# Hand-synchronised raw kernel for a macaron block: sorted top-2 expert FFN, causal attention, and a second expert FFN

A Trainium2 kernel in raw Bass, reviewed for correctness before it was run.

## The reference

~~~python
import numpy as np
import jax
import jax.numpy as jnp
def _softmax(x, axis=-1):
    return jax.nn.softmax(x, axis=axis)
def _gelu(x):
    return jax.nn.gelu(x, approximate=True)
def _silu(x):
    return jax.nn.silu(x)
def _sigmoid(x):
    return jax.nn.sigmoid(x)
def _layernorm(x, axis=-1, eps=1e-05):
    m = jnp.mean(x, axis=axis, keepdims=True)
    v = jnp.var(x, axis=axis, keepdims=True)
    return (x - m) / jnp.sqrt(v + eps)
def _scatter_add(tgt, idx, src, axis=0):
    return tgt.at[idx].add(src)
def _segment_sum(src, seg, n):
    return jax.ops.segment_sum(src, seg, n)
kernel_name = 'mk_macaron_d1_jaxref_r8_60652c'
def setup_inputs(seed: int=0):
    np.random.seed(seed)
    _w = jnp.asarray
    def _L0_attn_setup():
        import jax, jax.numpy as jnp
        import numpy as np
        B, S, D = (4, 256, 128)
        key = jax.random.key(seed)
        k1, k2, k3, k4 = jax.random.split(key, 4)
        x = jax.random.normal(k1, (B, S, D), dtype=jnp.float32)
        Qw = jax.random.normal(k2, (D, D), dtype=jnp.float32) / 40
        Kw = jax.random.normal(k3, (D, D), dtype=jnp.float32) / 40
        Vw = jax.random.normal(k4, (D, D), dtype=jnp.float32) / 40
        return {'x': x, 'Qw': Qw, 'Kw': Kw, 'Vw': Vw}
    _L0_attn_in = _L0_attn_setup()
    def _L0_ffn_setup():
        import jax, jax.numpy as jnp
        import numpy as np
        B, S, D, H, E = (2, 256, 128, 512, 8)
        key = jax.random.key(seed)
        k0, k1, k2, k3 = jax.random.split(key, 4)
        x = jax.random.normal(k0, (B, S, D), dtype=jnp.float32)
        router_w = jax.random.normal(k1, (E, D), dtype=jnp.float32) * 0.02
        w1 = jax.random.normal(k2, (E, D, H), dtype=jnp.float32) * 0.02
        w2 = jax.random.normal(k3, (E, H, D), dtype=jnp.float32) * 0.02
        return {'x': x, 'router_w': router_w, 'w1': w1, 'w2': w2}
    _L0_ffn_in = _L0_ffn_setup()
    _d = {'L0_attn_x': _L0_attn_in['x'], 'L0_attn_Qw': _L0_attn_in['Qw'], 'L0_attn_Kw': _L0_attn_in['Kw'], 'L0_attn_Vw': _L0_attn_in['Vw'], 'L0_ffn_router_w': _L0_ffn_in['router_w'], 'L0_ffn_w1': _L0_ffn_in['w1'], 'L0_ffn_w2': _L0_ffn_in['w2']}
    _x0 = _d['L0_attn_x']
    _d['L0_attn_x'] = jax.random.normal(jax.random.fold_in(jax.random.key(seed), 1), (4, 512, 128), dtype=_x0.dtype)
    del _x0
    return _d
def reference(L0_attn_x, L0_attn_Qw, L0_attn_Kw, L0_attn_Vw, L0_ffn_router_w, L0_ffn_w1, L0_ffn_w2):
    def _L0_attn_ref(x, Qw, Kw, Vw):
        import jax, jax.numpy as jnp
        import numpy as np
        B, S, D = (4, 256, 128)
        Q = x @ Qw
        K = x @ Kw
        V = x @ Vw
        d = x.shape[-1]
        S_len = x.shape[-2]
        mask = jnp.where(jnp.tril(jnp.ones((S_len, S_len), dtype=x.dtype)) == 0, -jnp.inf, 0.0).astype(x.dtype)
        scores = jnp.einsum('bqd,bkd->bqk', Q, K) / jnp.sqrt(jnp.asarray(d, x.dtype))
        scores = scores + mask
        attn = jax.nn.softmax(scores, axis=-1)
        return jnp.einsum('bqk,bkd->bqd', attn, V)
    def _L0_ffn_ref(x, router_w, w1, w2):
        import jax, jax.numpy as jnp
        import numpy as np
        B, S, D, H, E = (2, 256, 128, 512, 8)
        b, s, d = x.shape
        e = router_w.shape[0]
        xf = x.reshape(-1, d)
        probs = jax.nn.softmax(xf @ router_w.T, axis=-1)
        topv, topi = jax.lax.top_k(probs, 2)
        topv = topv / (topv.sum(axis=-1, keepdims=True) + 1e-09)
        cw = (jax.nn.one_hot(topi, e, dtype=xf.dtype) * topv[..., None]).sum(axis=1)
        h = jax.nn.gelu(jnp.einsum('td,edh->teh', xf, w1), approximate=False)
        y = jnp.einsum('teh,ehd->ted', h, w2)
        out = jnp.einsum('te,ted->td', cw, y)
        return out.reshape(b, s, d)
    x = L0_attn_x
    x = x + 0.5 * _L0_ffn_ref(_layernorm(x, axis=-1), L0_ffn_router_w, L0_ffn_w1, L0_ffn_w2)
    x = x + _L0_attn_ref(_layernorm(x, axis=-1), L0_attn_Qw, L0_attn_Kw, L0_attn_Vw)
    x = x + 0.5 * _L0_ffn_ref(_layernorm(x, axis=-1), L0_ffn_router_w, L0_ffn_w1, L0_ffn_w2)
    return x
_drawn_inputs = setup_inputs
def setup_inputs(seed=0):
    import zlib
    import numpy as np
    out = dict(_drawn_inputs(seed))
    spreads = {}
    factors = {'L0_attn_Qw': 8.0, 'L0_attn_Kw': 8.0}
    for name, (base, spread) in spreads.items():
        noise = np.random.default_rng([zlib.crc32(name.encode()), seed]).standard_normal(out[name].shape)
        drawn = base * np.exp(spread * noise) if base else spread * noise
        out[name] = jnp.asarray(drawn.astype(out[name].dtype))
    for name, factor in factors.items():
        out[name] = (out[name] * factor).astype(out[name].dtype)
    return out
~~~

## The kernel

A first version; none has passed the check yet.

The kernel computes half an MoE FFN, causal attention and another half MoE FFN over 2048 tokens in two groups of eight tiles. Instead of running every expert on every token, it ranks tokens by chosen expert with small matmuls, scatters them into 128-row slots padded per expert, and runs 23 blocks per group through a four-stage pipeline with the expert's weights picked by register offset. Weights and activations are split into high and low float32r parts, so that three fast matmuls come close to fp32. The five engines are ordered only by explicit semaphores, and each expert phase is a short prologue, a runtime loop unrolled by four, and an epilogue.

~~~python
from contextlib import ExitStack
import concourse.bass as bass
from concourse import mybir
F32 = mybir.dt.float32
F32R = mybir.dt.float32r
BF16 = mybir.dt.bfloat16
I32 = mybir.dt.int32
ALU = mybir.AluOpType
ACT = mybir.ActivationFunctionType
AX = mybir.AxisListType.X
P = 128
D = 128
H = 512
E = 8
TOP = 2
BATCH, SEQ = 4, 512
TILES = BATCH * SEQ // P
GROUPS = 2
GT = TILES // GROUPS
HALF = GT // 2
HC = H // P
MAX_BLOCKS = (GT * P * TOP + (P - 1) * E) // P
LAG = 3
UNROLL = 4
LOOPS = (MAX_BLOCKS - LAG) // UNROLL
assert LOOPS * UNROLL + LAG == MAX_BLOCKS
LN_EPS = 1e-5
TOPK_EPS = 1e-9
SCORE_SCALE = float(D) ** -0.5
MASKED = -3.0e38
RSQRT_MAGIC = float(0x5F3759DF)
NEWTON_STEPS = 3
def macaron(nc, x, q_w, k_w, v_w, router_w, w1, w2, out):
    with ExitStack() as ctx:
        def sb(name, shape, dt=F32):
            return ctx.enter_context(nc.sbuf_tensor(name, shape, dt))
        def sem(name):
            return ctx.enter_context(nc.semaphore(name))
        slots_in = [nc.dram_tensor(f"slots_in{g}", (MAX_BLOCKS * P, D), F32).ap() for g in range(GROUPS)]
        slots_out = [nc.dram_tensor(f"slots_out{g}", (MAX_BLOCKS * P, D), F32).ap() for g in range(GROUPS)]
        w1_raw, w2_raw = sb("w1_raw", [P, E, H]), sb("w2_raw", [P, E, HC, D])
        w1_hi, w1_lo = sb("w1_hi", [P, E * H], F32R), sb("w1_lo", [P, E * H], F32R)
        w2_hi, w2_lo = sb("w2_hi", [P, E * H], F32R), sb("w2_lo", [P, E * H], F32R)
        qw, kw, vw = sb("qw", [P, D]), sb("kw", [P, D]), sb("vw", [P, D])
        router_rows, router_T = sb("router_rows", [E, D]), sb("router_T", [P, E])
        ident, ident16 = sb("ident", [P, P]), sb("ident16", [P, P], BF16)
        before16 = sb("before16", [P, P], BF16)
        ones16 = sb("ones16", [P, P], BF16)
        causal16 = sb("causal16", [P, P], BF16)
        rev_e = sb("rev_e", [P, E])
        block_floor = sb("block_floor", [P, E, GT])
        block_no = sb("block_no", [1, MAX_BLOCKS, E - 1])
        zeros = sb("zeros", [P, MAX_BLOCKS * D])
        xs = sb("xs", [P, TILES, D])
        xn = [sb(f"xn{g}", [P, GT, D]) for g in range(GROUPS)]
        stats, moments = sb("stats", [P, GT, 6]), sb("moments", [P, GT, 2])
        var_eps, rstd, newton = sb("var_eps", [P, GT]), sb("rstd", [P, GT]), sb("newton", [P, GT])
        half_bits = sb("half_bits", [P, GT], I32)
        nT = sb("nT", [P, 2, HALF * P])
        logit, shifted, expd = sb("logit", [P, GT, E]), sb("shifted", [P, GT, E]), sb("expd", [P, GT, E])
        key, logit2, work = sb("key", [P, GT, E]), sb("logit2", [P, GT, E]), sb("work", [P, GT, E])
        pick1, pick2 = sb("pick1", [P, GT, E]), sb("pick2", [P, GT, E])
        picked16 = sb("picked16", [P, GT, E], BF16)
        top, best = sb("top", [P, GT]), sb("best", [P, GT])
        prob1, prob2, den = sb("prob1", [P, GT]), sb("prob2", [P, GT]), sb("den", [P, GT])
        gate = [sb(f"gate{g}", [P, TOP, GT]) for g in range(GROUPS)]
        over = sb("over", [P, E, GT])
        n_blocks, last_block, first_block = sb("n_blocks", [P, E]), sb("last_block", [P, E]), sb("first_block", [P, E])
        slot = sb("slot", [P, GT, E])
        slot_f = sb("slot_f", [P, TOP, GT])
        slot_of = [sb(f"slot_of{g}", [P, TOP, GT], I32) for g in range(GROUPS)]
        past = sb("past", [1, MAX_BLOCKS, E - 1])
        expert_f = sb("expert_f", [1, MAX_BLOCKS])
        expert_at = [sb(f"expert_at{g}", [1, MAX_BLOCKS], I32) for g in range(GROUPS)]
        xb = [sb(f"xb{k}", [P, D]) for k in range(UNROLL)]
        xT_hi = [sb(f"xT_hi{k}", [P, P], F32R) for k in range(2)]
        xT_lo = [sb(f"xT_lo{k}", [P, P], F32R) for k in range(2)]
        act = [sb(f"act{k}", [P, H]) for k in range(2)]
        aT_hi = [sb(f"aT_hi{k}", [P, H], F32R) for k in range(2)]
        aT_lo = [sb(f"aT_lo{k}", [P, H], F32R) for k in range(2)]
        yb = [sb(f"yb{k}", [P, D]) for k in range(UNROLL)]
        y_rows = [sb(f"y_rows{g}", [P, GT, TOP, D]) for g in range(GROUPS)]
        QT, KT, V = sb("QT", [P, SEQ]), sb("KT", [P, SEQ]), sb("V", [P, HALF, D])
        probs = [sb(f"probs{k}", [P, SEQ]) for k in range(2)]
        probs_T = sb("probs_T", [P, SEQ])
        neg_max, exp_bias = sb("neg_max", [P, TILES]), sb("exp_bias", [P, TILES])
        row_sum, row_inv = sb("row_sum", [P, TILES]), sb("row_inv", [P, TILES])
        bank = [ctx.enter_context(nc.psum_tensor(f"bank{k}", [P, 512], F32)) for k in range(8)]
        xT_ps, h_ps, aT_ps, y_ps = bank[0:2], bank[2:4], bank[4:6], bank[6:8]
        nT_ps = bank[0:2]
        logit_ps, rank_ps, count_ps, router_ps = bank[2], bank[3], bank[4], bank[5]
        q_ps, k_ps, v_ps, s_ps, pT_ps, o_ps = bank[2], bank[3], bank[4], bank[5:7], bank[7], bank[0:2]
        x_in = [sem(f"x_in{g}") for g in range(GROUPS)]
        router_in, attn_w_in, w1_in, w2_in = sem("router_in"), sem("attn_w_in"), sem("w1_in"), sem("w2_in")
        consts, zeros_set, slots_zeroed = sem("consts"), sem("zeros_set"), sem("slots_zeroed")
        router_T_ps, router_T_sb = sem("router_T_ps"), sem("router_T_sb")
        w_hi_done, w_lo_done = sem("w_hi_done"), sem("w_lo_done")
        dve_step = sem("dve_step")
        normed, nT_written, nT_copied, nT_used = sem("normed"), sem("nT_written"), sem("nT_copied"), sem("nT_used")
        shifted_ready, expd_ready = sem("shifted_ready"), sem("expd_ready")
        picked_ready, ranked, routed = sem("picked_ready"), sem("ranked"), sem("routed")
        scattered = [sem(f"scattered{g}") for g in range(GROUPS)]
        gathered = [[sem(f"gathered{g}_{t}") for t in range(GT)] for g in range(GROUPS)]
        x_loaded = [sem(f"x_loaded{k}") for k in range(UNROLL)]
        y_stored = [sem(f"y_stored{k}") for k in range(UNROLL)]
        xT_ready, xhi_ready, xlo_ready = sem("xT_ready"), sem("xhi_ready"), sem("xlo_ready")
        h_ready, act_ready, aT_ready = sem("h_ready"), sem("act_ready"), sem("aT_ready")
        ahi_ready, alo_ready, y_ready, y_copied = sem("ahi_ready"), sem("alo_ready"), sem("y_ready"), sem("y_copied")
        q_written, k_written = sem("q_written"), sem("k_written")
        q_copied, k_copied, v_copied = sem("q_copied"), sem("k_copied"), sem("v_copied")
        scored, bias_ready, exped = sem("scored"), sem("bias_ready"), sem("exped")
        pT_written, pT_copied, o_written, attended = sem("pT_written"), sem("pT_copied"), sem("o_written"), sem("attended")
        combined, out_stored = sem("combined"), sem("out_stored")
        block = ctx.enter_context(nc.Block())
        NORM_OF_ROUTE = [0, 1, 3, 5]
        NORM_OF_ATTEND = [2, 4]
        def group_tiles(g):
            return range(g * GT, (g + 1) * GT)
        def nth(c, i):
            return c + UNROLL * i
        def uses(c, i):
            return c // UNROLL + 1 + i
        def run_steps(eng, p, step):
            base = p * MAX_BLOCKS
            for s in range(LAG):
                step([L for L in range(LAG + 1) if s - L >= 0], base + s, s, 0)
            with eng.Fori(0, LOOPS) as i:
                for j in range(UNROLL):
                    step(list(range(LAG + 1)), base + LAG + j, LAG + j, i)
            for s in range(MAX_BLOCKS, MAX_BLOCKS + LAG):
                step([L for L in range(LAG + 1) if s - L < MAX_BLOCKS], base + s, s, 0)
        @block.sync
        def _(sp):
            x_tiles = x.rearrange("b (t p) d -> p (b t) d", p=P)
            for g in range(GROUPS):
                for h in range(2):
                    t0 = g * GT + h * HALF
                    sp.dma_start(xs[:, t0:t0 + HALF, :], x_tiles[:, t0:t0 + HALF, :]).then_inc(x_in[g], 16)
                if g == 0:
                    sp.dma_start(router_rows[:], router_w).then_inc(router_in, 16)
            for e in range(0, E, 2):
                sp.dma_start(w1_raw[:, e:e + 2, :], w1[e:e + 2].rearrange("e d h -> d e h")).then_inc(w1_in, 16)
            for e in range(0, E, 2):
                sp.dma_start(w2_raw[:, e:e + 2], w2[e:e + 2].rearrange("e (c p) d -> p e c d", p=P)).then_inc(w2_in, 16)
            for dst, src in ((qw, q_w), (kw, k_w), (vw, v_w)):
                sp.dma_start(dst[:], src).then_inc(attn_w_in, 16)
            def load(g, b, c, i):
                k = c % UNROLL
                if c >= UNROLL:
                    sp.wait_ge(xT_ready, nth(c, i) - UNROLL + 1)
                sp.dma_start(xb[k][:], slots_in[g][bass.ds(b * P, P), :]).then_inc(x_loaded[k], 16)
            def store(g, b, c, i):
                k = c % UNROLL
                sp.wait_ge(y_copied, nth(c, i) + 1)
                sp.dma_start(slots_out[g][bass.ds(b * P, P), :], yb[k][:]).then_inc(y_stored[k], 16)
            def expert_phase(p):
                g = p % GROUPS
                base = p * MAX_BLOCKS
                sp.wait_ge(scattered[g], 16 * TOP * GT * (p // GROUPS + 1))
                for b in range(UNROLL):
                    load(g, b, base + b, 0)
                with sp.Fori(0, LOOPS - 1) as i:
                    for j in range(UNROLL):
                        store(g, j + UNROLL * i, base + j, i)
                        load(g, j + UNROLL * (i + 1), base + j + UNROLL, i)
                for b in range(UNROLL * (LOOPS - 1), MAX_BLOCKS):
                    store(g, b, base + b, 0)
                    if b + UNROLL < MAX_BLOCKS:
                        load(g, b + UNROLL, base + b + UNROLL, 0)
            for p in range(2 * GROUPS):
                expert_phase(p)
            o_tiles = out.rearrange("b (t p) d -> p (b t) d", p=P)
            for g in range(GROUPS):
                for h in range(2):
                    t0 = g * GT + h * HALF
                    sp.wait_ge(combined, (GROUPS + g) * GT + (h + 1) * HALF)
                    sp.dma_start(o_tiles[:, t0:t0 + HALF, :], xs[:, t0:t0 + HALF, :]).then_inc(out_stored, 16)
            sp.wait_ge(out_stored, 16 * 2 * GROUPS)
        @block.gpsimd
        def _(pool):
            pool.memset(zeros[:], 0.0).then_inc(zeros_set, 1)
            pool.memset(ident[:], 0.0).then_inc(consts, 1)
            pool.memset(ident16[:], 0.0).then_inc(consts, 1)
            pool.memset(before16[:], 1.0).then_inc(consts, 1)
            pool.memset(ones16[:], 1.0).then_inc(consts, 1)
            pool.memset(causal16[:], 0.0).then_inc(consts, 1)
            pool.wait_ge(consts, 5)
            for m in (ident, ident16):
                pool.affine_select(out=m[:], in_=m[:], compare_op=ALU.not_equal, fill=1.0, base=0,
                                   pattern=[[-1, P]], channel_multiplier=1).then_inc(consts, 1)
            pool.affine_select(out=before16[:], in_=before16[:], compare_op=ALU.is_gt, fill=0.0, base=0,
                               pattern=[[1, P]], channel_multiplier=-1).then_inc(consts, 1)
            pool.affine_select(out=causal16[:], in_=causal16[:], compare_op=ALU.is_ge, fill=MASKED, base=0,
                               pattern=[[-1, P]], channel_multiplier=1).then_inc(consts, 1)
            pool.iota(rev_e[:], [[-1, E]], base=E, channel_multiplier=0,
                      allow_small_or_imprecise_dtypes=True).then_inc(consts, 1)
            pool.iota(block_floor[:], [[0, E], [P, GT]], base=0, channel_multiplier=0,
                      allow_small_or_imprecise_dtypes=True).then_inc(consts, 1)
            pool.iota(block_no[:], [[1, MAX_BLOCKS], [0, E - 1]], base=0, channel_multiplier=0,
                      allow_small_or_imprecise_dtypes=True).then_inc(consts, 1)
            pool.wait_ge(zeros_set, 1)
            for g in range(GROUPS):
                pool.dma_start(slots_in[g].rearrange("(p n) d -> p (n d)", p=P), zeros[:]).then_inc(slots_zeroed, 16)
            pool.wait_ge(slots_zeroed, 16 * GROUPS)
            def scatter(r):
                g = r % GROUPS
                pool.wait_ge(routed, r + 1)
                for t in range(GT):
                    for k in range(TOP):
                        pool.indirect_dma_start(
                            slots_in[g], bass.IndirectOffsetOnAxis(ap=slot_of[g][:, k, t:t + 1], axis=0),
                            xn[g][:, t, :], None).then_inc(scattered[g], 16)
            def gather(p):
                g = p % GROUPS
                for k in range(UNROLL):
                    done = len([G for G in range((p + 1) * MAX_BLOCKS) if G % UNROLL == k])
                    pool.wait_ge(y_stored[k], 16 * done)
                for t in range(GT):
                    for k in range(TOP):
                        pool.indirect_dma_start(
                            y_rows[g][:, t, k, :], None, slots_out[g],
                            bass.IndirectOffsetOnAxis(ap=slot_of[g][:, k, t:t + 1], axis=0)
                        ).then_inc(gathered[g][t], 16)
            scatter(0)
            scatter(1)
            gather(0)
            gather(1)
            scatter(2)
            scatter(3)
            gather(2)
            gather(3)
        @block.scalar
        def _(sc):
            def copy_nT(n, h):
                idx = 2 * n + h
                sc.wait_ge(nT_written, idx + 1)
                if idx >= 2:
                    sc.wait_ge(nT_used, idx - 1)
                nc.scalar.copy(nT[:, h, :], nT_ps[h][:]).then_inc(nT_copied, 1)
            def route(r):
                for h in range(2):
                    copy_nT(NORM_OF_ROUTE[r], h)
                sc.wait_ge(shifted_ready, r + 1)
                nc.scalar.activation(expd[:], shifted[:], ACT.Exp).then_inc(expd_ready, 1)
            def split_weights():
                for src, dst, arrived in ((w1_raw[:].rearrange("p e h -> p (e h)"), w1_hi, w1_in),
                                          (w2_raw[:].rearrange("p e c d -> p (e c d)"), w2_hi, w2_in)):
                    sc.wait_ge(arrived, 16 * E // 2)
                    for q in range(4):
                        part = slice(q * E * H // 4, (q + 1) * E * H // 4)
                        nc.scalar.copy(dst[:, part], src[:, part]).then_inc(w_hi_done, 1)
            def expert_step(stages, c, b, i):
                if 1 in stages:
                    G, k = nth(c - 1, i), (c - 1) % 2
                    sc.wait_ge(h_ready, G + 1)
                    if c - 1 >= 2:
                        sc.wait_ge(aT_ready, G - 1)
                    nc.scalar.activation(act[k][:], h_ps[k][:], ACT.Gelu).then_inc(act_ready, 1)
                if 2 in stages:
                    G, k = nth(c - 2, i), (c - 2) % 2
                    sc.wait_ge(aT_ready, G + 1)
                    if c - 2 >= 2:
                        sc.wait_ge(y_ready, G - 1)
                    nc.scalar.copy(aT_hi[k][:], aT_ps[k][:]).then_inc(ahi_ready, 1)
            def attend(a):
                for h in range(2):
                    copy_nT(NORM_OF_ATTEND[a], h)
                for h in range(2):
                    B = 2 * a + h
                    sc.wait_ge(q_written, B + 1)
                    if B:
                        sc.wait_ge(scored, HALF * B)
                    nc.scalar.copy(QT[:], q_ps[:]).then_inc(q_copied, 1)
                    sc.wait_ge(nT_used, 2 * NORM_OF_ATTEND[a] + h + 1)
                    if B:
                        sc.wait_ge(o_written, HALF * B)
                    nc.scalar.copy(V[:].rearrange("p t d -> p (t d)"), v_ps[:]).then_inc(v_copied, 1)
                    def soften(i):
                        Q, w = HALF * B + i, (i + 1) * P
                        sc.wait_ge(bias_ready, Q + 1)
                        if Q >= 2:
                            sc.wait_ge(pT_written, Q - 1)
                        nc.scalar.activation(probs[Q % 2][:, 0:w], s_ps[Q % 2][:, 0:w], ACT.Exp,
                                             bias=exp_bias[:, Q:Q + 1], scale=SCORE_SCALE,
                                             accum_out=row_sum[:, Q:Q + 1]).then_inc(exped, 1)
                    def copy_pT(i):
                        Q, w = HALF * B + i, (i + 1) * P
                        sc.wait_ge(pT_written, Q + 1)
                        if Q:
                            sc.wait_ge(o_written, Q)
                        nc.scalar.copy(probs_T[:, 0:w], pT_ps[:, 0:w]).then_inc(pT_copied, 1)
                    soften(0)
                    for i in range(HALF):
                        if i + 1 < HALF:
                            soften(i + 1)
                        copy_pT(i)
            sc.wait_ge(router_T_ps, 1)
            nc.scalar.copy(router_T[:], router_ps[:, 0:E]).then_inc(router_T_sb, 1)
            route(0)
            route(1)
            split_weights()
            run_steps(sc, 0, expert_step)
            run_steps(sc, 1, expert_step)
            attend(0)
            route(2)
            attend(1)
            route(3)
            run_steps(sc, 2, expert_step)
            run_steps(sc, 3, expert_step)
        @block.vector
        def _(dve):
            v = nc.vector
            steps = [0]
            def then(ins):
                ins.then_inc(dve_step, 1)
                steps[0] += 1
                dve.wait_ge(dve_step, steps[0])
                return ins
            def normalise(n, g):
                t0 = g * GT
                for t in range(GT):
                    last = v.bn_stats(stats[:, t, :], xs[:, t0 + t, :])
                then(last)
                for t in range(GT):
                    last = v.bn_aggr(moments[:, t, :], stats[:, t, :])
                then(last)
                then(v.tensor_scalar(var_eps[:], moments[:, :, 1], LN_EPS, None, ALU.add))
                then(v.tensor_scalar(half_bits[:], var_eps[:].bitcast(I32), 1, None, ALU.logical_shift_right))
                then(v.tensor_scalar(rstd[:].bitcast(I32), half_bits[:], -1.0, RSQRT_MAGIC, ALU.mult, ALU.add))
                for _ in range(NEWTON_STEPS):
                    then(v.tensor_tensor(newton[:], rstd[:], rstd[:], ALU.mult))
                    then(v.scalar_tensor_tensor(newton[:], newton[:], -0.5, var_eps[:], ALU.mult, ALU.mult))
                    then(v.scalar_tensor_tensor(rstd[:], newton[:], 1.5, rstd[:], ALU.add, ALU.mult))
                for t in range(GT):
                    v.tensor_scalar(xn[g][:, t, :], xs[:, t0 + t, :], moments[:, t, 0:1], rstd[:, t:t + 1],
                                    ALU.subtract, ALU.mult).then_inc(normed, 1)
            def per_tile(a):
                return a[:].unsqueeze(2).to_broadcast([P, GT, E])
            def pick(scores, chosen):
                then(v.tensor_reduce(top[:], scores[:], AX, ALU.max))
                then(v.tensor_tensor(key[:], scores[:], per_tile(top), ALU.is_equal))
                then(v.tensor_tensor(key[:], key[:], rev_e[:].unsqueeze(1).to_broadcast([P, GT, E]), ALU.mult))
                then(v.tensor_reduce(best[:], key[:], AX, ALU.max))
                then(v.tensor_tensor(chosen[:], key[:], per_tile(best), ALU.is_equal))
            def route(r):
                g, n = r % GROUPS, NORM_OF_ROUTE[r]
                normalise(n, g)
                dve.wait_ge(nT_used, 2 * n + 2)
                then(v.tensor_copy(logit[:], logit_ps[:, 0:GT * E].rearrange("p (t e) -> p t e", e=E)))
                then(v.tensor_reduce(top[:], logit[:], AX, ALU.max))
                v.tensor_tensor(shifted[:], logit[:], per_tile(top), ALU.subtract).then_inc(shifted_ready, 1)
                pick(logit, pick1)
                then(v.scalar_tensor_tensor(logit2[:], pick1[:], MASKED, logit[:], ALU.mult, ALU.add))
                pick(logit2, pick2)
                v.tensor_tensor(picked16[:], pick1[:], pick2[:], ALU.add).then_inc(picked_ready, 1)
                dve.wait_ge(expd_ready, r + 1)
                then(v.tensor_reduce(den[:], expd[:], AX, ALU.add))
                then(v.reciprocal(prob1[:], den[:]))
                then(v.tensor_tensor(work[:], expd[:], pick2[:], ALU.mult))
                then(v.tensor_reduce(prob2[:], work[:], AX, ALU.add))
                then(v.tensor_tensor(prob2[:], prob2[:], prob1[:], ALU.mult))
                then(v.scalar_tensor_tensor(den[:], prob1[:], TOPK_EPS, prob2[:], ALU.add, ALU.add))
                then(v.reciprocal(den[:], den[:]))
                then(v.scalar_tensor_tensor(gate[g][:, 0, :], prob1[:], 0.5, den[:], ALU.mult, ALU.mult))
                then(v.scalar_tensor_tensor(gate[g][:, 1, :], prob2[:], 0.5, den[:], ALU.mult, ALU.mult))
                dve.wait_ge(ranked, r + 1)
                then(v.tensor_tensor(over[:], count_ps[:, 0:E].unsqueeze(2).to_broadcast([P, E, GT]),
                                     block_floor[:], ALU.is_gt))
                then(v.tensor_reduce(n_blocks[:], over[:], AX, ALU.add))
                then(v.tensor_tensor_scan(last_block[:], n_blocks[:], n_blocks[:], 0.0, ALU.add, ALU.bypass))
                then(v.tensor_tensor(first_block[:], last_block[:], n_blocks[:], ALU.subtract))
                then(v.scalar_tensor_tensor(
                    slot[:], first_block[:].unsqueeze(1).to_broadcast([P, GT, E]), float(P),
                    rank_ps[:, 0:GT * E].rearrange("p (t e) -> p t e", e=E), ALU.mult, ALU.add))
                for k, chosen in enumerate((pick1, pick2)):
                    then(v.tensor_tensor(work[:], slot[:], chosen[:], ALU.mult))
                    then(v.tensor_reduce(slot_f[:, k, :], work[:], AX, ALU.add))
                then(v.tensor_copy(slot_of[g][:], slot_f[:]))
                then(v.tensor_tensor(past[:], block_no[:],
                                     last_block[0:1, 0:E - 1].unsqueeze(1).to_broadcast([1, MAX_BLOCKS, E - 1]),
                                     ALU.is_ge))
                then(v.tensor_reduce(expert_f[:], past[:], AX, ALU.add))
                v.tensor_scalar(expert_at[g][:], expert_f[:], float(H), None, ALU.mult).then_inc(routed, 1)
            def split_weights():
                part_no = 0
                for src, hi, lo in ((w1_raw[:].rearrange("p e h -> p (e h)"), w1_hi, w1_lo),
                                    (w2_raw[:].rearrange("p e c d -> p (e c d)"), w2_hi, w2_lo)):
                    for q in range(4):
                        part = slice(q * E * H // 4, (q + 1) * E * H // 4)
                        part_no += 1
                        dve.wait_ge(w_hi_done, part_no)
                        v.tensor_tensor(lo[:, part], src[:, part], hi[:, part].bitcast(F32),
                                        ALU.subtract).then_inc(w_lo_done, 1)
            def expert_step(stages, c, b, i):
                if 0 in stages:
                    G, k = nth(c, i), c % 2
                    dve.wait_ge(xT_ready, G + 1)
                    if c >= 2:
                        dve.wait_ge(h_ready, G - 1)
                    v.tensor_copy(xT_hi[k][:], xT_ps[k][:, 0:P]).then_inc(xhi_ready, 1)
                    dve.wait_ge(xhi_ready, G + 1)
                    v.tensor_tensor(xT_lo[k][:], xT_ps[k][:, 0:P], xT_hi[k][:].bitcast(F32),
                                    ALU.subtract).then_inc(xlo_ready, 1)
                if 2 in stages:
                    G, k = nth(c - 2, i), (c - 2) % 2
                    dve.wait_ge(ahi_ready, G + 1)
                    if c - 2 >= 2:
                        dve.wait_ge(y_ready, G - 1)
                    v.tensor_tensor(aT_lo[k][:], aT_ps[k][:], aT_hi[k][:].bitcast(F32),
                                    ALU.subtract).then_inc(alo_ready, 1)
                if 3 in stages:
                    c3 = c - 3
                    G, k = nth(c3, i), c3 % UNROLL
                    dve.wait_ge(y_ready, G + 1)
                    if c3 >= UNROLL:
                        dve.wait_ge(y_stored[k], 16 * (uses(c3, i) - 1))
                    v.tensor_copy(yb[k][:], y_ps[c3 % 2][:, 0:D]).then_inc(y_copied, 1)
            def combine(p):
                g = p % GROUPS
                for t in range(GT):
                    tile = xs[:, g * GT + t, :]
                    dve.wait_ge(gathered[g][t], 16 * TOP * (p // GROUPS + 1))
                    then(v.scalar_tensor_tensor(tile, y_rows[g][:, t, 0, :], gate[g][:, 0, t:t + 1], tile,
                                                ALU.mult, ALU.add))
                    v.scalar_tensor_tensor(tile, y_rows[g][:, t, 1, :], gate[g][:, 1, t:t + 1], tile,
                                           ALU.mult, ALU.add).then_inc(combined, 1)
                dve.wait_ge(combined, (p + 1) * GT)
            def attend(a):
                normalise(NORM_OF_ATTEND[a], a)
                for h in range(2):
                    B = 2 * a + h
                    dve.wait_ge(k_written, B + 1)
                    if B:
                        dve.wait_ge(scored, HALF * B)
                    v.tensor_copy(KT[:], k_ps[:]).then_inc(k_copied, 1)
                    def maxima(i):
                        Q, w = HALF * B + i, (i + 1) * P
                        dve.wait_ge(scored, Q + 1)
                        then(v.reduce_max(neg_max[:, Q:Q + 1], s_ps[Q % 2][:, 0:w], AX, negate=True))
                        v.tensor_scalar(exp_bias[:, Q:Q + 1], neg_max[:, Q:Q + 1], SCORE_SCALE, None,
                                        ALU.mult).then_inc(bias_ready, 1)
                    def finish(i):
                        Q = HALF * B + i
                        dve.wait_ge(exped, Q + 1)
                        then(v.reciprocal(row_inv[:, Q:Q + 1], row_sum[:, Q:Q + 1]))
                        dve.wait_ge(o_written, Q + 1)
                        v.scalar_tensor_tensor(xs[:, Q, :], o_ps[Q % 2][:, 0:D], row_inv[:, Q:Q + 1],
                                               xs[:, Q, :], ALU.mult, ALU.add).then_inc(attended, 1)
                    maxima(0)
                    for i in range(HALF):
                        if i + 1 < HALF:
                            maxima(i + 1)
                        finish(i)
                dve.wait_ge(attended, GT * (a + 1))
            dve.wait_ge(consts, 12)
            dve.wait_ge(x_in[0], 32)
            route(0)
            dve.wait_ge(x_in[1], 32)
            route(1)
            split_weights()
            run_steps(dve, 0, expert_step)
            run_steps(dve, 1, expert_step)
            dve.wait_ge(scattered[0], 16 * TOP * GT)
            combine(0)
            attend(0)
            route(2)
            dve.wait_ge(scattered[1], 16 * TOP * GT)
            combine(1)
            attend(1)
            route(3)
            run_steps(dve, 2, expert_step)
            run_steps(dve, 3, expert_step)
            combine(2)
            combine(3)
        @block.tensor
        def _(pe):
            def transpose_normed(n, g):
                for h in range(2):
                    idx = 2 * n + h
                    if idx >= 2:
                        pe.wait_ge(nT_copied, idx - 1)
                    for t in range(HALF):
                        pe.wait_ge(normed, n * GT + h * HALF + t + 1)
                        mm = nc.tensor.transpose(nT_ps[h][:, t * P:(t + 1) * P], xn[g][:, h * HALF + t, :], ident[:])
                    mm.then_inc(nT_written, 1)
            def route(r):
                g, n = r % GROUPS, NORM_OF_ROUTE[r]
                transpose_normed(n, g)
                if r:
                    pe.wait_ge(routed, r)
                for h in range(2):
                    pe.wait_ge(nT_copied, 2 * n + h + 1)
                    for t in range(HALF):
                        c = (h * HALF + t) * E
                        mm = nc.tensor.matmul(logit_ps[:, c:c + E], nT[:, h, t * P:(t + 1) * P], router_T[:],
                                              start=True, stop=True)
                    mm.then_inc(nT_used, 1)
                pe.wait_ge(picked_ready, r + 1)
                flat = picked16[:].rearrange("p t e -> p (t e)")
                nc.tensor.matmul(rank_ps[:, 0:GT * E], before16[:], flat, start=True, stop=False)
                for k in range(1, GT):
                    nc.tensor.matmul(rank_ps[:, k * E:GT * E], ones16[:], flat[:, 0:(GT - k) * E],
                                     start=False, stop=(k == GT - 1), skip_group_check=True)
                for t in range(GT):
                    mm = nc.tensor.matmul(count_ps[:, 0:E], ones16[:], picked16[:, t, :], start=(t == 0), stop=(t == GT - 1))
                mm.then_inc(ranked, 1)
            def expert_phase(p):
                g = p % GROUPS
                def expert_of(b, i):
                    return pe.value_load(expert_at[g][0:1, bass.ds(b + UNROLL * i, 1)],
                                         min_val=0, max_val=(E - 1) * H)
                def step(stages, c, s, i):
                    if 0 in stages:
                        G, k = nth(c, i), c % 2
                        pe.wait_ge(x_loaded[c % UNROLL], 16 * uses(c, i))
                        if c >= 2:
                            pe.wait_ge(xlo_ready, G - 1)
                        nc.tensor.transpose(xT_ps[k][:, 0:P], xb[c % UNROLL][:], ident[:]).then_inc(xT_ready, 1)
                    if 1 in stages:
                        c1 = c - 1
                        G, k = nth(c1, i), c1 % 2
                        at = expert_of(s - 1, i)
                        pe.wait_ge(xlo_ready, G + 1)
                        if c1 >= 2:
                            pe.wait_ge(act_ready, G - 1)
                        hi, lo = w1_hi[:, bass.ds(at, H)], w1_lo[:, bass.ds(at, H)]
                        nc.tensor.matmul(h_ps[k][:], xT_hi[k][:], hi, start=True, stop=False)
                        nc.tensor.matmul(h_ps[k][:], xT_hi[k][:], lo, start=False, stop=False)
                        nc.tensor.matmul(h_ps[k][:], xT_lo[k][:], hi, start=False, stop=True).then_inc(h_ready, 1)
                    if 2 in stages:
                        c2 = c - 2
                        G, k = nth(c2, i), c2 % 2
                        pe.wait_ge(act_ready, G + 1)
                        if c2 >= 2:
                            pe.wait_ge(alo_ready, G - 1)
                        for q in range(HC):
                            mm = nc.tensor.transpose(aT_ps[k][:, q * P:(q + 1) * P], act[k][:, q * P:(q + 1) * P], ident[:])
                        mm.then_inc(aT_ready, 1)
                    if 3 in stages:
                        c3 = c - 3
                        G, k = nth(c3, i), c3 % 2
                        at = expert_of(s - 3, i)
                        pe.wait_ge(alo_ready, G + 1)
                        if c3 >= 2:
                            pe.wait_ge(y_copied, G - 1)
                        for q in range(HC):
                            part = slice(q * P, (q + 1) * P)
                            hi, lo = w2_hi[:, bass.ds(at + q * P, D)], w2_lo[:, bass.ds(at + q * P, D)]
                            nc.tensor.matmul(y_ps[k][:, 0:D], aT_hi[k][:, part], hi, start=(q == 0), stop=False)
                            nc.tensor.matmul(y_ps[k][:, 0:D], aT_hi[k][:, part], lo, start=False, stop=False)
                            mm = nc.tensor.matmul(y_ps[k][:, 0:D], aT_lo[k][:, part], hi, start=False, stop=(q == HC - 1))
                        mm.then_inc(y_ready, 1)
                run_steps(pe, p, step)
            def attend(a):
                n = NORM_OF_ATTEND[a]
                transpose_normed(n, a)
                pe.wait_ge(nT_copied, 2 * n + 2)
                for h in range(2):
                    B = 2 * a + h
                    if B:
                        pe.wait_ge(v_copied, B)
                        pe.wait_ge(k_copied, B)
                    nc.tensor.matmul(q_ps[:], qw[:], nT[:, h, :], start=True, stop=True).then_inc(q_written, 1)
                    nc.tensor.matmul(k_ps[:], kw[:], nT[:, h, :], start=True, stop=True).then_inc(k_written, 1)
                    for t in range(HALF):
                        mm = nc.tensor.matmul(v_ps[:, t * D:(t + 1) * D], nT[:, h, t * P:(t + 1) * P], vw[:],
                                              start=True, stop=True)
                    mm.then_inc(nT_used, 1)
                    def score(i):
                        Q, w = HALF * B + i, (i + 1) * P
                        if Q >= 2:
                            pe.wait_ge(exped, Q - 1)
                        nc.tensor.matmul(s_ps[Q % 2][:, 0:w], QT[:, i * P:(i + 1) * P], KT[:, 0:w], start=True, stop=False)
                        nc.tensor.matmul(s_ps[Q % 2][:, i * P:w], ident16[:], causal16[:], start=False, stop=True,
                                         skip_group_check=True).then_inc(scored, 1)
                    def mix(i):
                        Q = HALF * B + i
                        pe.wait_ge(exped, Q + 1)
                        if Q:
                            pe.wait_ge(pT_copied, Q)
                        for j in range(i + 1):
                            mm = nc.tensor.transpose(pT_ps[:, j * P:(j + 1) * P], probs[Q % 2][:, j * P:(j + 1) * P], ident[:])
                        mm.then_inc(pT_written, 1)
                        pe.wait_ge(pT_copied, Q + 1)
                        pe.wait_ge(v_copied, B + 1)
                        if Q >= 2:
                            pe.wait_ge(attended, Q - 1)
                        for j in range(i + 1):
                            mm = nc.tensor.matmul(o_ps[Q % 2][:, 0:D], probs_T[:, j * P:(j + 1) * P], V[:, j, :],
                                                  start=(j == 0), stop=(j == i))
                        mm.then_inc(o_written, 1)
                    pe.wait_ge(q_copied, B + 1)
                    pe.wait_ge(k_copied, B + 1)
                    score(0)
                    for i in range(HALF):
                        if i + 1 < HALF:
                            score(i + 1)
                        mix(i)
            pe.wait_ge(consts, 12)
            pe.wait_ge(router_in, 16)
            nc.tensor.transpose(router_ps[:, 0:E], router_rows[:], ident[0:E, 0:E]).then_inc(router_T_ps, 1)
            pe.wait_ge(router_T_sb, 1)
            route(0)
            route(1)
            pe.wait_ge(routed, 2)
            pe.wait_ge(w_lo_done, 8)
            expert_phase(0)
            expert_phase(1)
            pe.wait_ge(y_copied, 2 * MAX_BLOCKS)
            pe.wait_ge(attn_w_in, 48)
            attend(0)
            pe.wait_ge(attended, GT)
            route(2)
            pe.wait_ge(routed, 3)
            attend(1)
            pe.wait_ge(attended, 2 * GT)
            route(3)
            pe.wait_ge(routed, 4)
            expert_phase(2)
            expert_phase(3)
_INS = ['L0_attn_x', 'L0_attn_Qw', 'L0_attn_Kw', 'L0_attn_Vw', 'L0_ffn_router_w', 'L0_ffn_w1', 'L0_ffn_w2']
def kernel(**inputs):
    import numpy as _np
    import concourse.bacc as _bacc
    from concourse import mybir as _mybir
    from concourse.bass_utils import run_bass_kernel_spmd as _run
    nc = _bacc.Bacc("TRN2", target_bir_lowering=False, num_devices=1)
    arrays, args = {}, []
    for name in _INS:
        a = _np.ascontiguousarray(inputs[name])
        arrays[f"in_{name}"] = a
        args.append(nc.dram_tensor(f"in_{name}", a.shape, _mybir.dt.from_np(a.dtype), kind="ExternalInput").ap())
    out = nc.dram_tensor("out", inputs['L0_attn_x'].shape, _mybir.dt.float32, kind="ExternalOutput").ap()
    macaron(nc, *args, out)
    r = _run(nc, [arrays], core_ids=[0])
    return r.results[0]["out"]
~~~

## The check

The check is the build for the chip, then a run in the instruction-level simulator with its race detector on. The run must end, and the outputs must be finite and agree with the reference within bounds. The ways it can end:

A. it passes
B. a data race: two accesses to the same memory (SBUF, PSUM or DRAM) that nothing orders, a PSUM bank conflict among them
C. a semaphore race: a wait that different increments can meet, or an increment or clear that is not ordered with a wait and can change what the wait sees
D. deadlock or hang: instructions wait on each other for ever, whether the build finds the cycle, the simulator stops, or the run times out
E. NaN or inf turns up in an output or on the way
F. wrong values: finite, but they differ from the reference by more than the check allows
G. a read of memory that was never written or still holds another tile's data, or an access out of bounds
H. the build refuses the kernel: no space, an operand or instruction that the hardware rules do not allow, or a check of the builder such as low-precision accumulation
I. the chip stops the program with an error

## The review, before the run

**Space and sizes.** `MAX_BLOCKS` = 3064 // 128 = 23 and `LOOPS` = 5, so the assert holds. SBUF comes to about 187,000 bytes per partition, which fits. All eight PSUM banks are used, and about 70 semaphores.

**Routing.** `before16` counts earlier rows in a tile, and the shifted `ones16` matmuls add earlier tiles. `over` gives ceil(count/128). `expert_at` is at most 3584, so every `bass.ds` slice ends by column 4096. Ties take the first index. Safe.

**Constants and norm counts.** `consts` reaches 5 + 4 + 3 = 12. `nT_used` reaches 2, 4, 6, 8, 10, 12 in the order route, route, attend, route, attend, route, which matches every wait. `normed` grows by 8 per norm. Safe.

**Attention.**
- `s_ps` is guarded by `exped`, `pT_ps` by `pT_copied`, and `o_ps` by `attended`.
- `V` is guarded by `o_written`.
- Banks 0 to 7 change role only after `nT_copied`, `y_copied`, `attended` or `routed` waits.
- The mask of -3e38 is finite in bf16, and exp gives 0.

Safe.

**DRAM slots.** Rows are zeroed before the scatter. Later pad rows hold old finite data. SP waits for all 256 increments of `scattered`. Each gather waits for every store of its phase. Safe, if the detector looks at actual scattered rows.

**Expert pipeline guards.** These are Python conditions on the static `c`, while the block number is `nth(c, i)`. In phase 0, `base` is 0 and the loop body has c = 3..6 for every trip. Any guard that is false for those values is absent from all five trips.
- PE stage 2, `if c2 >= 2`, is dropped for c2 = 1. The previous step's stage 3 already waited for `alo_ready` of block G-2. Covered.
- PE stage 3, `if c3 >= 2`, is dropped for c3 = 0 and 1. `alo_ready` ≥ G+1 comes from DVE step G+2, after the copy of y block G-2 in DVE step G+1. Covered by DVE order.
- ACT and DVE stage 2, `if c - 2 >= 2`, are dropped for block 1 + 4i. `aT_ready` for G comes after PE's y matmuls for G-2, and DVE gets the same through `ahi_ready`. Covered.
- DVE stage 3 has `if c3 >= UNROLL: dve.wait_ge(y_stored[k], 16 * (uses(c3, i) - 1))`. In phase 0's loop c3 = 0..3, so the wait is never emitted, although blocks 4 to 19 reuse `yb`.

**The last one, with numbers.** On trip i = 1, j = 0, DVE writes block 4 into `yb[0]`. SP earlier issued the store of block 0 from `yb[0]`, whose completion is announced only on `y_stored[0]`. Before block 20 the only other waiter on that semaphore is none: Pool waits on it in `gather(0)`, for all of phase 0. DVE's own chain runs `y_ready` ← `x_loaded` ← load of block 4.

SP issued that load just after the store, but issue is not completion. The Trainium skill's DMA page says that completion is not FIFO per issuing engine, and names the completion semaphore as the ordering a kernel author has. It does say that a later descriptor on one ring finishes after an earlier one has read, and the load takes about as long as the store. Values will therefore probably be right, but no wait on `y_stored[0]` orders the DMA read before the DVE write. A happens-before detector should report it. Phases 1 to 3 have c3 ≥ 23, and the phase 0 epilogue has c3 ≥ 20, so they do wait.

**`xb` by contrast.** SP peels the first four loads, so its loop has c ≥ 4 and always waits on `xT_ready`. Safe.

**Deadlock.** SP, PE, ACT and DVE were traced through blocks 0 to 4, the phase change (block 23 waits for `x_loaded[3]` = 96, its sixth load) and both attention halves. No cycle found.

**Numerics.** Three Newton steps suffice, the hi/lo products are near fp32, and Gelu is the exact form. Safe.

**Build.** The register-valued `wait_ge`, `tensor_tensor_scan` with bypass and `reduce_max(negate=True)` cannot be confirmed from the code.

Least trusted place: the `c3 >= UNROLL` guard on `yb`.

A 12%, B 72%, C 4%, D 2%, E 1%, F 2%, G 1%, H 5%, I 1%
Forecast: B

## The result

The version failed with a data race.

~~~text
RaceCondition: Single-core race (core 0)
WRITE(top) without proper synchronization with prior op READ(top) which is DVE instruction #39, but this WRITE is only synchronized with DVE instructions through #38.
Prior Instruction I-1485 : DVE TensorTensor wait:S[dve_step]>=16 out=[dt.float32@shifted_set:[[64, 128], [1, 64]]] in=[dt.float32@logit_set:[[64, 128], [1, 64]], dt.float32@top_set:[[8, 128], [1, 8], [0, 8]]] op=AluOpType.subtract  update:S[shifted_ready]++1
Current Instruction I-1486 : DVE TensorReduce out=[dt.float32@top_set:[[8, 128], [1, 8]]] in=[dt.float32@logit_set:[[64, 128], [8, 8], [1, 8]]] op=AluOpType.max axis=AxisListType.X  update:S[dve_step]++1
~~~

## The repair

A later version passed the same check. Against the failing version:

~~~diff
--- before.py
+++ after.py
@@ -349,6 +349,7 @@
                 then(v.tensor_copy(logit[:], logit_ps[:, 0:GT * E].rearrange("p (t e) -> p t e", e=E)))
                 then(v.tensor_reduce(top[:], logit[:], AX, ALU.max))
                 v.tensor_tensor(shifted[:], logit[:], per_tile(top), ALU.subtract).then_inc(shifted_ready, 1)
+                dve.wait_ge(shifted_ready, r + 1)
                 pick(logit, pick1)
                 then(v.scalar_tensor_tensor(logit2[:], pick1[:], MASKED, logit[:], ALU.mult, ALU.add))
                 pick(logit2, pick2)
@@ -497,10 +498,11 @@
                     mm.then_inc(nT_used, 1)
                 pe.wait_ge(picked_ready, r + 1)
                 flat = picked16[:].rearrange("p t e -> p (t e)")
-                nc.tensor.matmul(rank_ps[:, 0:GT * E], before16[:], flat, start=True, stop=False)
+                nc.tensor.matmul(rank_ps[:, 0:GT * E], before16[:], flat, start=True, stop=True,
+                                 skip_group_check=True)
                 for k in range(1, GT):
                     nc.tensor.matmul(rank_ps[:, k * E:GT * E], ones16[:], flat[:, 0:(GT - k) * E],
-                                     start=False, stop=(k == GT - 1), skip_group_check=True)
+                                     start=False, stop=True, skip_group_check=True)
                 for t in range(GT):
                     mm = nc.tensor.matmul(count_ps[:, 0:E], ones16[:], picked16[:, t, :], start=(t == 0), stop=(t == GT - 1))
                 mm.then_inc(ranked, 1)
@@ -570,7 +572,8 @@
                         Q, w = HALF * B + i, (i + 1) * P
                         if Q >= 2:
                             pe.wait_ge(exped, Q - 1)
-                        nc.tensor.matmul(s_ps[Q % 2][:, 0:w], QT[:, i * P:(i + 1) * P], KT[:, 0:w], start=True, stop=False)
+                        nc.tensor.matmul(s_ps[Q % 2][:, 0:w], QT[:, i * P:(i + 1) * P], KT[:, 0:w], start=True, stop=True,
+                                         skip_group_check=True)
                         nc.tensor.matmul(s_ps[Q % 2][:, i * P:w], ident16[:], causal16[:], start=False, stop=True,
                                          skip_group_check=True).then_inc(scored, 1)
                     def mix(i):
~~~

## Which parts matter

Each of these was run through the same check:

- only the part of the repair at lines 500 to 503 (from `nc.tensor.matmul(rank_ps[:, 0:GT * E], before16[:], flat, start=True, `) of the failing version: failed with a data race, as before
- only the part of the repair at lines 573 to 573 (from `nc.tensor.matmul(s_ps[Q % 2][:, 0:w], QT[:, i * P:(i + 1) * P], KT[:, `) of the failing version: failed with a data race, as before
- the repair without its part at lines 352 to 352 (from `pick(logit, pick1)`) of the failing version: failed with a data race, as before

## Why

The fault is a write-after-read on `top` inside the Vector engine's `route`:

- `then(v.tensor_reduce(top[:], logit[:], AX, ALU.max))` writes `top` and waits on `dve_step`.
- `v.tensor_tensor(shifted[:], logit[:], per_tile(top), ALU.subtract).then_inc(shifted_ready, 1)` reads `top`. It does not go through `then`, so Vector increments `shifted_ready` and moves on without waiting.
- `pick(logit, pick1)` opens with `then(v.tensor_reduce(top[:], scores[:], AX, ALU.max))`, which writes `top` again. `then` waits only after its own instruction, so nothing stands between the read and this write.

The numbers in the message fit the first call, `route(0)`. `normalise` issues 8 `bn_stats`, 8 `bn_aggr`, 3 operations for the seed of the inverse root, 9 Newton operations and 8 writes of `xn`, which is 36. The copy into `logit` is #37, the first maximum #38 and the subtraction #39.

The `dve_step` count up to there is 2 + 3 + 9 + 2 = 16, which is the printed `wait:S[dve_step]>=16` on the subtraction. That wait covers instructions through #38. I-1486, the maximum in `pick`, is printed with no wait of its own, so #39 is not known to have finished when `top` is overwritten. For this pair on the Vector engine the detector does not take order of issue as order of access.

The line that removes this is `dve.wait_ge(shifted_ready, r + 1)`, placed between the subtraction and `pick`. Only that subtraction increments `shifted_ready`, once per `route`, so the value r + 1 means that this call's read of `top` is finished. The ordering is a real one. The repair without that line failed with a data race as before, so the line is needed.

The rewrite happens to be harmless in value: `pick(logit, pick1)` reduces the same `logit` with the same maximum, so `top` receives the numbers it already holds. The later `pick(logit2, pick2)` does change `top`, but it comes after several `then` waits on instructions behind the subtraction.

The changes of `stop` and `skip_group_check` at `rank_ps` and `s_ps` concern how PSUM accumulation groups are marked. They add no ordering, and each of them alone failed with a data race as before. They have nothing to do with this message.

The evidence does not settle whether those PSUM lines were needed for the pass. The wait alone was not run. In the failing version the group on `rank_ps` is opened by a matmul with `stop=False` and its only `stop=True` is on a matmul with `skip_group_check=True`, and a later check may object to that, but no output shows it.

The guard `if c3 >= UNROLL:` on `yb` is unchanged in the version that passed, so it did not fail this check. Why the checker accepts it is not shown.

## On a chip

Probably no harm on a chip: by the code, the second maximum writes the same values into `top` that the subtraction is reading, so either order gives the same `shifted`. The Trainium skill's "VectorE: DVE Perf Modes" measures stale same-engine reads after a write when no semaphore stands between, but it gives no measurement of a write following a read, and nothing shown ran this kernel on a chip.

## The review in hindsight

The letter was right and the cause was wrong. The review put its weight on `yb` and wrote "A happens-before detector should report it." The version that passed keeps `if c3 >= UNROLL:` as it was, so the detector did not report it. The review had itself stated the rule that speaks against a harmful overlap: a later descriptor on one ring finishes after an earlier one has read. It then set that aside without knowing what the detector models.

The real fault lies in the paragraph headed "Routing", which ends in "Safe." That paragraph checks ranks, block counts and offsets, and never asks what orders one Vector instruction against the next over `top`, `key` and `work`.

The code gives the warning. The helper `then` follows an operation with a wait, and nearly every operation in `route` uses it. The exceptions in its own body are the operations that signal another engine with a bare `then_inc`. Listing these and looking at the next instruction after each would have shown the subtraction reading `top` and the first line of `pick` writing it.

## What to carry to other kernels

In hand-synchronised code, check hazards between two instructions of the same engine as carefully as those between engines, write-after-read included: this check rejected one here even though the rewritten values are equal. Where a helper adds a wait after each operation, list the operations that bypass it, typically those whose increment is meant for another engine, and see what the next instructions overwrite. A scratch tile shared between a caller and a helper, as `top` is here, is a likely place. For each such pair, check that a wait between the two names a count that cannot be reached before the first instruction has finished; here that wait is on the increment the engine already makes.
